# A change to a kernel

A Trainium2 kernel in raw Bass. Each change is traced through the code before it is run; then its result is given, and at the end why.

## The inputs

From the reference program:

~~~python
kernel_name = 'mk_xattn_ffn_d1_seqx_r4_39b0d5'
~~~

The reference program's inputs, by name, type and shape:

~~~text
x: float32 [2, 1024, 256]
ctx_1024: float32 [2, 64, 256]
fside_BxS2_0: float32 [2, 64]
L0_xattn_in_proj_weight: float32 [768, 256]
L0_xattn_in_proj_bias: float32 [768]
L0_xattn_out_proj_weight: float32 [256, 256]
L0_xattn_out_proj_bias: float32 [256]
L0_ffn_gate_w: float32 [8, 256]
L0_ffn_expert_bias: float32 [8]
L0_ffn_w1: float32 [8, 256, 704]
L0_ffn_w2: float32 [8, 704, 256]
L0_ffn_w3: float32 [8, 256, 704]
~~~

## The kernel

This version passes the check below. Parts that the changes do not touch are left out, as marked.

~~~python
from contextlib import ExitStack
import concourse.bass as bass
from concourse import mybir
ALU = mybir.AluOpType
ACT = mybir.ActivationFunctionType
F32 = mybir.dt.float32
F16 = mybir.dt.float16
I32 = mybir.dt.int32
AX = mybir.AxisListType
P = 128
LN_EPS = 1e-5
TINY = 1.2e-38
def xattn_moe(nc, x, ctx_in, abundance, w_in, b_in, w_out, b_out, gate_w, expert_bias, w1, w2, w3, out):
    B, N, D = x.shape
    S2 = ctx_in.shape[1]
    HD = 16
    H = D // HD
    E, _, F = w1.shape
    KD = D // P
# ... lines 20 to 22 left out
    T = B * UT
    TOK = B * N
    SL = H * S2
    HS = SL // 2
# ... lines 27 to 31 left out
    HALF = W13 + W2H
    WE = 2 * HALF
    FH = F // 2
    XR = D + E
    assert B == 2 and KD == 2 and E == 8 and UT == 8 and KF == 6 and FL == P // 2
    with ExitStack() as stack:
        def sb(name, shape, dt=F32):
            return stack.enter_context(nc.sbuf_tensor(name, shape, dt))
# ... lines 40 to 47 left out
        ARENA = T * D + B * KD * SL
        arena = sb("arena", [P, ARENA])
        stage = [[sb(f"stage_w13_{i}", [P, W13]) for i in range(2)], [sb(f"stage_w2_{i}", [P, W2H]) for i in range(2)]]
        class Region:
            def __init__(self, base, start=0):
                self.base, self.at = base, start
            def __call__(self, cols, dt=F32):
                words = cols if dt != F16 else (cols + 1) // 2
                assert self.at + words <= self.base.shape[-1], (self.at, words)
                a = self.base[:, self.at:self.at + words]
                self.at += words
# ... lines 59 to 66 stand in the diff
        probT = [take(SL) for _ in range(2)]
        xn = [sb(f"xn{i}", [P, D]) for i in range(2)]
        xn2 = [sb(f"xn2{i}", [P, D]) for i in range(2)]
        take = Region(arena)
        oneh_b = take(T * TOPK * P, F16).rearrange("p (n s) -> p n s", s=P)
        oneh_a = take(T * TOPK * J).rearrange("p (n j) -> p n j", j=J)
        val_a = take(T * TOPK * (J + 1), F16).rearrange("p (n j) -> p n j", j=J + 1)
        count_w = take(E * T).rearrange("p (e t) -> p e t", e=E)
        assert take.at <= T * D
        take = Region(arena, T * D)
# ... lines 77 to 91 left out
        take = Region(arena)
# ... lines 93 to 107 left out
        ones16 = sb("ones16", [P, P], F16)
# ... lines 109 to 118 left out
        gateT = sb("gateT", [P, KD, E])
        woT = sb("woT", [P, KD, D])
        v_blk = sb("v_blk", [P, B, 8, 2 * NOUT])
        beta = sb("beta", [P, B, SL], F16)
        bo16 = sb("bo16", [P, D], F16)
        ebias = sb("ebias", [P, E])
        take = Region(w_hi[:, 3 * WE:(E - 1) * WE].bitcast(F32))
        prep = take(6 * D).rearrange("p (r d) -> p r d", r=6)
        wo_n = take(2 * D).rearrange("p (r d) -> p r d", r=2)
# ... lines 128 to 134 stand in the diff
        rows6 = take(P)[0:6]
        cols6 = take(6)
        bias_qk, ab_col = cols6[:, 0:4], cols6[:, 4:6]
        bq_blk = take(2 * 8).rearrange("p (c h) -> p c h", c=2)
        bv_row = take(D)[0:1]
        take = Region(w_lo[:, 3 * WE:(E - 1) * WE].bitcast(F32))
        bo_all = take(D)
        ab_log = take(B)
        ab_mask = take(B)
        bias_sum = take(B * H)
        bias_rest = take(B * H)
# ... lines 146 to 148 left out
        head_mask = take(8)
        zero_rows = take(D)
        FIRST = 4
        REST = T - FIRST
# ... lines 153 to 155 left out
        rsw = sb("rsw", [P, 3 * FIRST])
        rsw1 = sb("rsw1", [P, 3 * (T - FIRST)])
        st2 = sb("st2", [P, 6])
# ... lines 159 to 166 stand in the diff
        oT = sb("oT", [P, KD * P])
        xn2T = sb("xn2T", [P, KD * P])
        logits = sb("logits", [P, T, E])
        sel16 = sb("sel16", [P, T, E], F16)
        bank = [stack.enter_context(nc.psum_tensor(f"bank{i}", [P, 512], F32)) for i in range(2)]
# ... lines 172 to 185 stand in the diff
            get_idx gat0 gat1 put_idx put_done sc_tmp sc_ready gt_ps gt_hi gt_lo h_ps silu_done h_ready ht_ps ht_hi ht_lo
            y_ps y_ready copied carried_dve carried_pool""".split()
# ... lines 188 to 205 left out
        PIECES = [(0, g, kind, g) for g in range(2) for kind in range(2)]
# ... lines 207 to 222 left out
        def piece_columns(n):
            e, g, kind, _ = PIECES[n]
# ... lines 225 to 228 left out
        def here(t, lag):
            return t is None or 0 <= t - lag < T
# ... lines 231 to 240 left out
        def rsqrt(eng, r, v, ve, w, w2, chain, base):
# ... lines 242 to 251 left out
            scalar_op(r.bitcast(I32), ve.bitcast(I32), -0.5, float(0x5F3759DF), ALU.mult, ALU.add)
            go(eng.tensor_tensor(w, r, r, ALU.mult))
            go(eng.tensor_tensor(w, w, ve, ALU.mult))
            scalar_op(w2, w, 0.375, -1.25, ALU.mult, ALU.add)
            go(eng.tensor_tensor(w2, w2, w, ALU.mult))
            scalar_op(w2, w2, 1.875, None, ALU.add)
            go(eng.tensor_tensor(r, r, w2, ALU.mult))
            go(eng.tensor_tensor(w, r, r, ALU.mult))
            go(eng.tensor_tensor(w, w, ve, ALU.mult))
            scalar_op(w2, w, -0.5, 1.5, ALU.mult, ALU.add)
            go(eng.tensor_tensor(r, r, w2, ALU.mult))
# ... lines 263 to 270 stand in the diff
        def _(sp):
            sp.dma_start(ctx_n, ctx_in.rearrange("b s d -> (b s) d")).then_inc(s["ctx_load"], 16)
            w_in_v = w_in.rearrange("(r p) d -> p r d", p=P)
            sp.dma_start(prep[:, 2:6, :], w_in_v[:, 2:6, :]).then_inc(s["wkv_load"], 16)
            sp.dma_start(prep[:, 0:2, :], w_in_v[:, 0:2, :]).then_inc(s["wq_load"], 16)
            sp.dma_start(wo_n, w_out.rearrange("(r p) d -> p r d", p=P)).then_inc(s["wo_load"], 16)
            sp.wait_ge(s["wkv_load"], 16)
            for b in range(B):
                sp.dma_start(xs[:, b:T:2, :], x[b].rearrange("(u p) d -> p u d", p=P)).then_inc(s[f"x_load{b}"], 16)
            def load(n, kind=None, expert=None):
                if kind is None:
# ... lines 282 to 289 left out
                dst, loaded = stage[kind][buf], w_loads[kind][buf]
                if kind == 0:
                    src = (w1, w3)[g][e]
                    src = src.rearrange("(k p) f -> p k f", p=P) if expert is None else src.rearrange("e (k p) f -> p (e k) f", p=P)
                    sp.dma_start(dst.rearrange("p (k f) -> p k f", k=KD), src).then_inc(loaded, 16)
                    return
                src = w2[e] if expert is None else w2[e].rearrange("e f d -> (e f) d")
                c0 = g * KF // 2 * P
                full = KF // 2 - 1
                sp.dma_start(dst[:, 0:full * D].rearrange("p (c d) -> p c d", c=full),
                             src[c0:c0 + full * P, :].rearrange("(c p) d -> p c d", p=P)).then_inc(loaded, 16)
                c0 += full * P
                for r in range(2):
                    rows = c0 + r * FL if g == 0 else c0
                    sp.dma_start(dst[r * FL:(r + 1) * FL, full * D:W2H], src[rows:rows + FL, :]).then_inc(loaded, 16)
# ... lines 305 to 309 left out
            def step(u, par, t):
# ... lines 311 to 320 left out
                if here(t, 2):
# ... lines 322 to 327 left out
                    sp.wait_ge(s["x2_ready"], bt + 1)
# ... lines 329 to 349 left out
        def _(pool):
# ... lines 351 to 364 left out
            const(pool.affine_select(out=head_mask[:, :], in_=head_mask[:, :], compare_op=ALU.is_ge, fill=0.0,
                                     base=0, pattern=[[-HD, 8]], channel_multiplier=1))
            const(pool.affine_select(out=head_mask[:, :], in_=head_mask[:, :], compare_op=ALU.is_ge, fill=0.0,
                                     base=HD - 1, pattern=[[HD, 8]], channel_multiplier=-1))
            const(pool.memset(key_diag[:, :], 0.0))
            for half in range(2):
                const(pool.affine_select(out=key_diag[:, :], in_=key_diag[:, :], compare_op=ALU.not_equal, fill=1.0,
                                         base=-half * S2, pattern=[[-1, S2]], channel_multiplier=1))
            const(pool.memset(low_rows[:, :], -1.0))
            const(pool.memset(low_rows[0:S2, :], 0.0))
            const(pool.memset(shares16[:, :], 2.0 / P))
# ... lines 376 to 386 stand in the diff
                            allow_small_or_imprecise_dtypes=True))
            for b in range(B):
# ... lines 389 to 399 left out
            pool.wait_ge(s["bias_parts"], 1)
            for b in range(B):
                pool.tensor_tensor(beta[:, b, :].rearrange("p (h s) -> p h s", h=H),
                                   bias16[:, b * H:(b + 1) * H, None].broadcast_to([P, H, S2]),
                                   key_diag[:, None, :].broadcast_to([P, H, S2]), ALU.mult).then_inc(s["beta_s"], 1)
            def weights_low(number, staged, cols):
                pool.wait_ge(s["whi"], number + 1)
                pool.tensor_tensor(w_lo[:, cols], staged[:, :], w_hi[:, cols], ALU.subtract).then_inc(s["wlo"], 1)
# ... lines 408 to 412 left out
            def step(u, par, t):
                tt = 2 * u + par
                if t == 1:
                    pool.wait_ge(s["ln1_mv"], T)
# ... lines 417 to 436 left out
            pool.wait_ge(s["score_st"], 16 * B)
# ... lines 438 to 449 left out
            def step(j, par):
                static = isinstance(j, int)
# ... lines 452 to 470 left out
        def _(act):
            act.dma_start(rows6[0:4, :], b_in[0:4 * P].rearrange("(r p) -> r p", p=P)).then_inc(s["row_loads"], 16)
            for r in range(2):
                act.dma_start(rows6[4:6, r * S2:(r + 1) * S2], abundance).then_inc(s["row_loads"], 16)
# ... lines 475 to 480 left out
            def weights_high(cols, count, kind, buf):
                loads = 16 if kind == 0 else 48
                act.wait_ge(w_loads[kind][buf], loads * (count + 1))
                act.activation(w_hi[:, cols], stage[kind][buf][:, :], ACT.Copy).then_inc(s["whi"], 1)
            def piece_high(n):
                weights_high(piece_columns(n), rank(n)[0], *PIECES[n][2:])
            act.wait_ge(s["ab_floor"], 1)
            act.activation(ab_log[:, :], ab_log[:, :], ACT.Ln).then_inc(s["ab_log_s"], 1)
            act.wait_ge(s["wkT_ps"], 1)
            act.activation(wkT, sc_ps[0][:, 0:KD * D].rearrange("p (k n) -> p k n", k=KD), ACT.Copy).then_inc(s["wkT_sb"], 1)
# ... lines 491 to 496 stand in the diff
            for b in range(B):
                act.wait_ge(s["v_ps"], b + 1)
                act.wait_ge(s["ab_mask_s"], 1)
                for r in range(2):
                    rows = slice(r * S2, (r + 1) * S2)
                    act.activation(v_blk[rows, b, :, r * NOUT:r * NOUT + HD],
                                   v_bank(b)[rows, :].rearrange("p (j r d) -> p j r d", j=8, r=2)[:, :, r, :], ACT.Identity,
# ... lines 504 to 521 stand in the diff
                    act.wait_ge(s["exp_in"], 1)
                    act.activation(r_small[1][:, 0:EARLY, :], r_small[1][:, 0:EARLY, :], ACT.Exp).then_inc(s["exp_out"], 1)
                if here(t, 1):
                    act.wait_ge(s["ssub"], tt)
                    act.activation(prob[1 - par], prob[1 - par], ACT.Exp).then_inc(s["p_exp"], 1)
                if t == 0:
# ... lines 528 to 534 stand in the diff
                    if t is None or bt >= 1:
                        act.wait_ge(s["logit_ps"], bt)
                    act.activation(xn2T[:, :], pt_ps2[:, 0:KD * P], ACT.Copy).then_inc(s["x2t_sb"], 1)
                if t is None:
# ... lines 539 to 541 left out
                if here(t, 2):
                    bt = tt - 2
                    act.wait_ge(s["ot_ps"], bt + 1)
# ... lines 545 to 550 stand in the diff
                        act.wait_ge(s["pt_ps"], 2 * bt + c + 1)
                        act.activation(probT[1 - par][:, c * HS:(c + 1) * HS], pt_ps2[:, c * HS:(c + 1) * HS], ACT.Copy)\
                            .then_inc(s["pt_sb"], 1)
                if t is not None:
# ... lines 555 to 557 left out
            act.wait_ge(s["pt_ps"], 2 * T)
# ... lines 559 to 564 left out
            def rows_high(j, par):
# ... lines 566 to 568 left out
                act.activation(gT_hi[par], bk6[:, 0:KD * P], ACT.Copy).then_inc(s["gt_hi"], 1)
            rows_high(0, 0)
            def step(j, par):
                static = isinstance(j, int)
                if not static or j < J:
# ... lines 574 to 583 left out
                    act.activation(hT_hi[par], hT_ps, ACT.Copy).then_inc(s["ht_hi"], 1)
            expert_steps(act, step)
        @block.vector
        def _(dve):
            def link(ins):
                n_d[0] += 1
                ins.then_inc(s["prep_dve"], 1)
                dve.wait_ge(s["prep_dve"], n_d[0])
            n_d = [0]
            dve.wait_ge(s["cols_ps"], 1)
            dve.tensor_copy(cols6, pt_ps2[:, 0:6]).then_inc(s["cols_sb"], 1)
            dve.wait_ge(s["cols_sb"], 1)
            dve.tensor_scalar(ab_log[:, :], ab_col, TINY, None, ALU.max).then_inc(s["ab_floor"], 1)
            dve.tensor_scalar(ab_mask[:, :], ab_col, 0.0, None, ALU.is_gt).then_inc(s["ab_mask_s"], 1)
            dve.wait_ge(s["consts"], N_CONST_EARLY)
            for c in range(2):
                dve.tensor_scalar(bq_blk[:, c, :], head_mask[:, :], bias_qk[:, c:c + 1], None, ALU.mult)\
                    .then_inc(s["bq_s"], 1)
            dve.wait_ge(s["ctxT_ps"], 1)
            for k in range(KD):
                dve.tensor_copy(ctxD[:, k],
                                bk6[:, k * P:(k + 1) * P].rearrange("p (b s) -> p b s", b=B)[:, :, None, :]
                                .broadcast_to([P, B, 2, S2])).then_inc(s["ctx_sb"], 1)
            dve.wait_ge(s["gT_ps"], 1)
            dve.tensor_copy(gateT[:, :, :], bk7[:, 0:KD * E].rearrange("p (k e) -> p k e", k=KD)).then_inc(s["gT_sb"], 1)
            for c in range(2):
                dve.wait_ge(s["kT_ps"], c + 1)
# ... lines 611 to 620 stand in the diff
                                   bk6[:, 0:B * H].rearrange("p (b n) -> p b n", b=B),
                                   ab_log[:, :, None].broadcast_to([P, B, H]), ALU.add))
            link(dve.tensor_copy(bias16, bias_sum))
            link(dve.scalar_tensor_tensor(out=bias_rest, in0=bias16, scalar=low_rows[:, 0:1], in1=bias_sum,
                                          op0=ALU.mult, op1=ALU.add))
            dve.tensor_copy(bias16, bias_rest).then_inc(s["bias_parts"], 1)
            def first_stats(tt):
                if tt < B:
                    dve.wait_ge(s[f"x_load{tt}"], 16)
                dve.bn_stats(st_all[:, tt, :], xs[:, tt, :]).then_inc(s["ln1_stats"], 1)
            def first_moments(a, b):
# ... lines 632 to 644 stand in the diff
            dve.wait_ge(s["ln1_mv"], FIRST)
            rsqrt(dve, rs_all[:, 0:FIRST], mv_all[:, 0:FIRST, 1], rsw[:, 0:FIRST], rsw[:, FIRST:2 * FIRST],
                  rsw[:, 2 * FIRST:3 * FIRST], "ln1_rstd", 0)
            def ln1(t, tt, par):
                at = slice(tt, tt + 1) if t is not None else bass.ds(tt, 1)
                dve.tensor_scalar(xn[par][:, :], tile(t, tt), mv_all[:, at, 0], rs_all[:, at], ALU.subtract, ALU.mult)\
# ... lines 651 to 661 stand in the diff
            def rlink(ins):
                n_r[0] += 1
                ins.then_inc(s["route"], 1)
                dve.wait_ge(s["route"], n_r[0])
            score, ex, biased, rank_e, pos = r_small
            def gate_shift(a, b):
                dve.wait_ge(s["logit_sb"], b)
                rlink(dve.tensor_reduce(t_max[:, a:b], logits[:, a:b, :], AX.X, ALU.max))
                dve.tensor_tensor(ex[:, a:b, :], logits[:, a:b, :], t_max[:, a:b, None].broadcast_to([P, b - a, E]),
                                  ALU.subtract).then_inc(s["exp_in"], 1)
            def gate_scores(a, b, group):
# ... lines 673 to 675 left out
                dve.tensor_tensor(score[:, a:b, :], ex[:, a:b, :], t_sum[:, a:b, None].broadcast_to([P, b - a, E]),
                                  ALU.mult).then_inc(s["scores_in"], 1)
# ... lines 678 to 691 left out
            def step(u, par, t):
# ... lines 693 to 695 left out
                def maxima(c):
                    dve.wait_ge(s["s_ps"], 2 * tt + c + 1)
                    hh = slice(c * H // 2, (c + 1) * H // 2)
                    dve.tensor_reduce(top[:, hh], sv[:, hh, :], AX.X, ALU.max).then_inc(s["smax"], 1)
# ... lines 700 to 706 left out
                if here(t, 0):
                    if t is None or t >= 1:
                        dve.wait_ge(s["ssub"], tt)
# ... lines 710 to 718 left out
                if t == 2:
                    dve.wait_ge(s["ln1_rstd_b"], RSQRT_OPS)
                if here(t, -2):
                    dve.wait_ge(s["xt_ps"], tt + 1)
                    ln1(t, tt + 2, par)
                if here(t, 2):
                    bt = tt - 2
                    dve.wait_ge(s["o_recip"], bt + 1)
                    if t is None or bt >= 1:
                        dve.wait_ge(s["ot_ps"], bt)
# ... lines 729 to 735 stand in the diff
                    link(dve.scalar_tensor_tensor(out=bo_rest, in0=bo16[:, :], scalar=low_rows[:, 0:1], in1=bo_all,
                                                  op0=ALU.mult, op1=ALU.add))
                    dve.tensor_copy(bo16[:, :], bo_rest).then_inc(s["bo_s"], 1)
                if here(t, 0):
                    maxima(1)
                    dve.wait_ge(s["smax"], 2 * (tt + 1))
                    if t is None or t >= 2:
# ... lines 743 to 748 stand in the diff
                    dve.wait_ge(s["ln2_rstd"], (bt + 1) * RSQRT_OPS)
                    if t is None or bt >= 2:
                        dve.wait_ge(xn2_st[bp], 16 * bu)
                        dve.wait_ge(s["x2t_ps"], bt - 1)
                    dve.tensor_scalar(xn2[bp][:, :], tile(t, bt), mv2[:, 0:1], rs2[:, 0:1], ALU.subtract, ALU.mult)\
                        .then_inc(s["xn2_ready"], 1)
                if t == T + 3:
                    ranks(0, EARLY)
# ... lines 757 to 764 stand in the diff
                    bt = tt - 2
                    dve.wait_ge(s["attn_ps"], bt + 1)
                    xt = tile(t, bt)
                    dve.tensor_tensor(xt, bk6[:, KD * P:2 * KD * P], xt, ALU.add).then_inc(s["x2_ready"], 1)
                    dve.wait_ge(s["x2_ready"], bt + 1)
                    if t is None or bt >= 1:
# ... lines 771 to 802 left out
            def one_hot_b(i):
                nn = slice(i * NP // 2, (i + 1) * NP // 2)
                dve.tensor_tensor(oneh_b[:, nn, :], iota_p[:, None, :].broadcast_to([P, NP // 2, P]),
                                  pb[:, nn, None].broadcast_to([P, NP // 2, P]), ALU.is_equal).then_inc(s["oneh_ready"], 1)
# ... lines 807 to 826 left out
            dve.tensor_scalar(tile_off[:, :], tile_exp[:, :], float(WE), None, ALU.mult).then_inc(s["experts_ready"], 1)
            dve.wait_ge(s["put_ready"], 1)
            dve.wait_ge(s["experts_ready"], 1)
            def slots(j, par):
                static = isinstance(j, int)
                dve.wait_ge(gathered[par], 16 * ((j - par) // 2 + 1) if static else 8 * (j - par) + 16)
# ... lines 833 to 835 left out
                dve.tensor_tensor(score_w[:, :], gx[par][:, D:XR], oh, ALU.mult).then_inc(s["sc_tmp"], 1)
# ... lines 837 to 839 left out
                dve.tensor_tensor(gT_lo[par], bk6[:, 0:KD * P], gT_hi[par], ALU.subtract).then_inc(s["gt_lo"], 1)
            slots(0, 0)
            def step(j, par):
                static = isinstance(j, int)
                if not static or j < J:
                    for a, b, at in ((0, FH, 0), (FH, F, FH), (LC, F, F)):
                        c = a // FH
                        dve.wait_ge(s["silu_done"], 2 * j + c + 1)
                        dve.scalar_tensor_tensor(out=hid[par][:, at:at + b - a], in0=h3_ps[:, c, a - c * FH:b - c * FH],
                                                 scalar=slot_score[par][:, 0:1], in1=sil[par][:, a:b],
                                                 op0=ALU.mult, op1=ALU.mult).then_inc(s["h_ready"], 1)
                    if not static or j + 1 < J:
                        slots(j + 1, 1 - par)
                if not static or j >= 1:
# ... lines 854 to 857 left out
                    dve.tensor_copy(y_sb[q], bk7[:, 0:D]).then_inc(s["y_ready"], 1)
                if not static or j < J:
                    dve.wait_ge(s["ht_hi"], j + 1)
                    dve.tensor_tensor(hT_lo[par], hT_ps[:, 0:LC], hT_hi[par][:, 0:LC], ALU.subtract).then_inc(s["ht_lo"], 1)
                    dve.tensor_tensor(hT_hi[par][FL:P, LC:KF * P], hT_ps[FL:P, LC:KF * P], hT_hi[par][FL:P, LC:KF * P],
                                      ALU.subtract).then_inc(s["ht_lo"], 1)
            expert_steps(dve, step)
        @block.tensor
        def _(pe):
            pe.wait_ge(s["consts"], N_CONST_EARLY)
            idt = ident[:, :]
            pe.wait_ge(s["row_loads"], 16 * ROW_DMAS)
            pe.transpose(pt_ps2[:, 0:6], rows6, ident[0:6, 0:6]).then_inc(s["cols_ps"], 1)
# ... lines 871 to 873 left out
            ins.then_inc(s["ctxT_ps"], 1)
            pe.wait_ge(s["wkv_load"], 16)
            for i, done in enumerate(("wkT_ps", "wvT_ps")):
                for k in range(KD):
                    for r in range(2):
                        ins = pe.transpose(sc_ps[0][:, i * 512 + k * D + r * P:i * 512 + k * D + (r + 1) * P],
                                           prep[:, 2 + 2 * i + r, k * P:(k + 1) * P], idt)
                ins.then_inc(s[done], 1)
            for k in range(KD):
                ins = pe.transpose(bk7[:, k * E:(k + 1) * E], gate_n[:, k * P:(k + 1) * P], ident[0:E, 0:E])
            ins.then_inc(s["gT_ps"], 1)
            pe.wait_ge(s["ctx_sb"], KD)
            pe.wait_ge(s["wkT_sb"], 1)
            for c in range(2):
                for k in range(KD):
# ... lines 889 to 894 stand in the diff
                for r in range(2):
                    ins = pe.transpose(pt_ps2[:, k * D + r * P:k * D + (r + 1) * P], wo_n[:, r, k * P:(k + 1) * P], idt)
            ins.then_inc(s["woT_ps"], 1)
            pe.wait_ge(s["gT_sb"], 1)
            pe.wait_ge(s["wvT_sb"], 1)
            for b in range(B):
# ... lines 901 to 903 left out
                pe.matmul(v_bank(b), ones_row[:, :], bv_row[:, :], start=False, stop=True).then_inc(s["v_ps"], 1)
            pe.wait_ge(s["kT_sb"], 2)
            pe.wait_ge(s["bq_s"], 2)
            for b in range(B):
                for c in range(2):
# ... lines 909 to 924 stand in the diff
                    pe.wait_ge(s["xt_lo"], tt)
# ... lines 926 to 953 stand in the diff
                    bt = tt - 2
                    pe.wait_ge(s["pt_sb"], 2 * (bt + 1))
                    if t is None or bt >= 1:
# ... lines 957 to 964 stand in the diff
                    ins.then_inc(s["o_ps"], 1)
# ... lines 966 to 971 stand in the diff
                    pe.wait_ge(s["xn2_ready"], bt + 1)
                    if t is None or bt >= 1:
                        pe.wait_ge(s["x2t_sb"], bt)
                    for k in range(KD):
                        ins = pe.transpose(pt_ps2[:, k * P:(k + 1) * P], xn2[par][:, k * P:(k + 1) * P], idt)
                    ins.then_inc(s["x2t_ps"], 1)
                if here(t, 0):
                    scores_half(par, 1).then_inc(s["s_ps"], 1)
                if here(t, 2):
                    bt = tt - 2
                    pe.wait_ge(s["o_norm"], bt + 1)
                    if t is None or bt >= 1:
                        pe.wait_ge(s["x2_ready"], bt)
                    if here(t, -1):
                        pe.wait_ge(s["xt_lo"], tt + 2)
# ... lines 987 to 992 stand in the diff
                    for c in range(2):
                        if t is None or bt >= 1:
                            pe.wait_ge(s["pt_sb"], 2 * bt)
                        if c == 0 and (t is None or bt >= 3):
                            pe.wait_ge(s["x2t_sb"], bt - 2)
                        for q in range(4):
# ... lines 999 to 1004 stand in the diff
                    if t == 2:
                        pe.wait_ge(s["bo_s"], 1)
                    o = bk6[:, KD * P:2 * KD * P]
# ... lines 1008 to 1022 stand in the diff
                ins = pe.matmul(bk6[:, 0:T * E], before_half[:, :], sel16[:, :, :].rearrange("p t e -> p (t e)"),
                                start=start, stop=not start, skip_group_check=True)
                return ins
            earlier_partitions(True)
            for t in range(T - 1):
                pe.matmul(bk6[:, (t + 1) * E:T * E].rearrange("p (t e) -> p t e", e=E), ones16[:, :],
                          sel16[:, t:t + 1, :].broadcast_to([P, T - 1 - t, E]), start=False, stop=False,
# ... lines 1030 to 1050 left out
            def step(j, par):
                static = isinstance(j, int)
# ... lines 1053 to 1063 left out
                if not static or j < J:
                    pe.wait_ge(s["gt_lo"], j + 1)
                    for c in range(2):
                        for ps, half in ((h1_ps, 0), (h3_ps, 1)):
                            for k in range(KD):
                                kk = slice(k * P, (k + 1) * P)
                                cols = bass.ds(w_at + (half * HALF + k * F + c * FH), FH)
# ... lines 1071 to 1077 left out
                if not static or j >= 1:
# ... lines 1079 to 1083 left out
                    for c in range(KF):
                        off = W13 + c * D if c < KF // 2 else HALF + W13 + (c - KF // 2) * D
                        cc = slice(c * P, (c + 1) * P)
                        cols = bass.ds(w_before + off, D)
# ... lines 1088 to 1118 left out
~~~

## The check

Each version is built for the chip and then run in the instruction-level simulator with its race detector on. The run must end, and the outputs must be finite and agree with the reference within bounds. A version can fail by a data race, a semaphore race, a deadlock, NaN or inf, wrong values, a read of memory that it has not written, or a refusal by the build. The simulator fills memory that was never written with NaN and refuses most reads of bytes that still belong to an earlier tile.

## Change 1, to the kernel above

~~~diff
--- before.py
+++ after.py
@@ -59,8 +59,10 @@
                 return a if dt == F32 else a.bitcast(dt)
         take = Region(arena)
         xs = take(T * D).rearrange("p (t d) -> p t d", t=T)
-        a_hi = [take(KD * SL, F16).rearrange("p (k n) -> p k n", k=KD) for _ in range(B)]
-        a_lo = [take(KD * SL, F16).rearrange("p (k n) -> p k n", k=KD) for _ in range(B)]
+        kb_hi, kb_lo = (take(2 * B * HS, F16).rearrange("p (c b n) -> p c b n", c=2, b=B) for _ in range(2))
+        wq_hi, wq_lo = (take(KD * D, F16).rearrange("p (k n) -> p k n", k=KD) for _ in range(2))
+        xT_hi, xT_lo = take(KD * P, F16), take(KD * P, F16)
+        qT_hi, qT_lo = ([take(2 * P, F16) for _ in range(2)] for _ in range(2))
         take = Region(w_hi[:, (E - 1) * WE:E * WE].bitcast(F32))
         prob = [take(SL) for _ in range(2)]
         take = Region(w_lo[:, (E - 1) * WE:E * WE].bitcast(F32))
@@ -128,7 +130,7 @@
         ctx_n = take(D)
         wkT = take(KD * D).rearrange("p (k n) -> p k n", k=KD)
         wvT = take(KD * D).rearrange("p (k n) -> p k n", k=KD)
-        k_blk = [take(B * HS).rearrange("p (b n) -> p b n", b=B) for _ in range(2)]
+        kT_hi, kT_lo = (take(2 * B * S2, F16).rearrange("p (c b s) -> p c b s", c=2, b=B) for _ in range(2))
         ctxD = take(KD * B * P).rearrange("p (k b r s) -> p k b r s", k=KD, b=B, r=2)
         kT = take(2 * B * P).rearrange("p (c b r s) -> p c b r s", c=2, b=B, r=2)
         gate_n = take(D)[0:E]
@@ -159,8 +161,6 @@
         mv2 = sb("mv2", [P, 2])
         rs2 = sb("rs2", [P, 1])
         rsw2 = sb("rsw2", [P, 3])
-        xT_hi = [sb(f"xThi{i}", [P, KD * P], F16) for i in range(2)]
-        xT_lo = [sb(f"xTlo{i}", [P, KD * P], F16) for i in range(2)]
         top = sb("top", [P, H])
         o_inv = sb("o_inv", [P, H])
         o_sb = sb("o_sb", [P, D])
@@ -172,14 +172,13 @@
         sc_ps = [stack.enter_context(nc.psum_tensor(f"sc{i}", [P, 1024], F32)) for i in range(2)]
         pt_ps2 = stack.enter_context(nc.psum_tensor("ptps", [P, 1024], F32))
         bk6, bk7 = bank
-        LG = 288
         h1_ps = sc_ps[0][:, :].rearrange("p (c n) -> p c n", c=2)[:, :, 0:FH]
         h3_ps = sc_ps[1][:, :].rearrange("p (c n) -> p c n", c=2)[:, :, 0:FH]
         hT_ps = pt_ps2[:, 0:KF * P]
         names = """consts ctx_load wkv_load wq_load wo_load row_loads bo_load eb_load x_load0 x_load1 w_loads00 w_loads01 w_loads10 w_loads11 xn2_st0 xn2_st1 x2_st0 x2_st1 score_st zero_st
-            cols_ps cols_sb ctxT_ps ctx_sb wkT_ps wkT_sb wvT_ps wvT_sb woT_ps woT_sb gT_ps gT_sb kT_ps kT_sb kblk0 kblk1
-            v_ps v_sb a_ps a_hi_s a_lo_s ab_floor ab_mask_s ab_log_s bq_s bias_ps prep_dve bias_parts beta_s bo_s
-            ln1_stats ln1_mv ln1_rstd ln1_rstd_b xn_ready xt_ps xt_hi xt_lo s_ps smax ssub p_exp pt_ps pt_sb
+            cols_ps cols_sb ctxT_ps ctx_sb wkT_ps wkT_sb wvT_ps wvT_sb woT_ps woT_sb gT_ps gT_sb kT_ps kT_sb kT16 kb_dve kb_pool wqT_ps wq_hi_s wq_lo_s
+            v_ps v_sb ab_floor ab_mask_s ab_log_s bq_s bias_ps prep_dve bias_parts beta_s bo_s
+            ln1_stats ln1_mv ln1_rstd ln1_rstd_b xn_ready xt_ps xt_hi xt_lo q_ps q_hi_s q_lo_s s_ps smax ssub p_exp pt_ps pt_sb
             o_ps o_recip o_norm ot_ps ot_sb attn_ps x2_ready ln2_stats ln2_mv ln2_rstd xn2_ready
             x2t_ps x2t_sb logit_ps logit_sb whi wlo
             route exp_in exp_out silu_table scores_in selected prefix_ps oneh_ready slots_ps get_ready put_ready experts_ready
@@ -263,8 +262,6 @@
             assert n[0] == RSQRT_OPS
         def v_bank(b):
             return bk7[:, 0:D] if b == 0 else pt_ps2[:, 512:512 + D]
-        def a_bank(n):
-            return sc_ps[n // 2 % 2][:, n % 2 * 512:n % 2 * 512 + HS]
         assert J % 2 == 1
         block = stack.enter_context(nc.Block())
         @block.sync
@@ -376,11 +373,12 @@
             const(pool.memset(v_blk[:, :, :, :], 0.0))
             const(pool.memset(zero_rows[:, :], 0.0))
             assert n_c[0] == N_CONST_EARLY
-            pool.wait_ge(s["kT_sb"], 2)
+            pool.wait_ge(s["kT16"], 2)
             for c in range(2):
-                pool.tensor_tensor(k_blk[c][:, 1, :].rearrange("p (h s) -> p h s", h=8),
-                                   kT[:, c, 1, 0:1, :].broadcast_to([P, 8, S2]),
-                                   head_mask[:, :, None].broadcast_to([P, 8, S2]), ALU.mult).then_inc(s["kblk1"], 1)
+                for dst, src in ((kb_hi, kT_hi), (kb_lo, kT_lo)):
+                    pool.tensor_tensor(dst[:, c, 1, :].rearrange("p (h s) -> p h s", h=8),
+                                       src[:, c, 1:2, :].broadcast_to([P, 8, S2]),
+                                       head_mask[:, :, None].broadcast_to([P, 8, S2]), ALU.mult).then_inc(s["kb_pool"], 1)
             const(pool.iota(iota_p[:, :], pattern=[[1, P]], base=0, channel_multiplier=0,
                             allow_small_or_imprecise_dtypes=True))
             const(pool.iota(pad_row[:, :], pattern=[[0, 1]], base=TOK + 1, channel_multiplier=1,
@@ -491,6 +489,9 @@
             act.wait_ge(s["wvT_ps"], 1)
             act.activation(wvT, sc_ps[0][:, 512:512 + KD * D].rearrange("p (k n) -> p k n", k=KD), ACT.Copy)\
                 .then_inc(s["wvT_sb"], 1)
+            act.wait_ge(s["wqT_ps"], 1)
+            act.activation(wq_hi, sc_ps[0][:, 0:KD * D].rearrange("p (k n) -> p k n", k=KD), ACT.Copy)\
+                .then_inc(s["wq_hi_s"], 1)
             act.wait_ge(s["woT_ps"], 1)
             act.activation(woT[:, :, :], pt_ps2[:, 0:2 * D].rearrange("p (k n) -> p k n", k=2), ACT.Copy)\
                 .then_inc(s["woT_sb"], 1)
@@ -504,18 +505,20 @@
                                    scale=ab_mask[rows, b:b + 1]).then_inc(s["v_sb"], 1)
                     act.activation(v_blk[rows, b, :, r * NOUT + HD:(r + 1) * NOUT],
                                    ab_mask[rows, b:b + 1, None].broadcast_to([S2, 8, 1]), ACT.Copy).then_inc(s["v_sb"], 1)
-            for n in range(8):
-                b, c, k = n // 4, n // 2 % 2, n % 2
-                act.wait_ge(s["a_ps"], n + 1)
-                act.activation(a_hi[b][:, k, c * HS:(c + 1) * HS], a_bank(n), ACT.Copy).then_inc(s["a_hi_s"], 1)
-            def tokens_high(tt, par, static):
+            def tokens_high(tt):
                 act.wait_ge(s["xt_ps"], tt + 1)
-                if not static or tt >= 2:
+                if not isinstance(tt, int) or tt >= 1:
+                    act.wait_ge(s["q_ps"], tt)
+                act.activation(xT_hi, bk6[:, 0:KD * P], ACT.Copy).then_inc(s["xt_hi"], 1)
+            def queries_high(tt, par):
+                act.wait_ge(s["q_ps"], tt + 1)
+                if not isinstance(tt, int) or tt >= 2:
                     act.wait_ge(s["s_ps"], 2 * (tt - 1))
-                act.activation(xT_hi[par][:, :], bk6[:, 0:KD * P], ACT.Copy).then_inc(s["xt_hi"], 1)
+                act.activation(qT_hi[par], bk7[:, 0:2 * P], ACT.Copy).then_inc(s["q_hi_s"], 1)
             for n in range(2):
                 piece_high(n)
-            tokens_high(0, 0, True)
+            tokens_high(0)
+            queries_high(0, 0)
             def step(u, par, t):
                 tt = 2 * u + par
                 if t == T + 2:
@@ -528,7 +531,7 @@
                     for n in range(2, 4):
                         piece_high(n)
                 if here(t, -1):
-                    tokens_high(tt + 1, 1 - par, t is not None)
+                    tokens_high(tt + 1)
                 if here(t, 4):
                     bt = tt - 4
                     act.wait_ge(s["x2t_ps"], bt + 1)
@@ -545,6 +548,8 @@
                     if t is None or bt >= 1:
                         act.wait_ge(s["attn_ps"], bt)
                     act.activation(oT[:, :], bk6[:, KD * P:2 * KD * P], ACT.Copy).then_inc(s["ot_sb"], 1)
+                if here(t, -1):
+                    queries_high(tt + 1, 1 - par)
                 if here(t, 1):
                     bt = tt - 1
                     for c in range(2):
@@ -611,10 +616,18 @@
                 dve.tensor_scalar(kT[:, c].rearrange("p b r s -> p (b r s)"), sc_ps[1][:, c * 512:c * 512 + B * P],
                                   bias_qk[:, 2 + c:3 + c], HD ** -0.5, ALU.add, ALU.mult).then_inc(s["kT_sb"], 1)
             dve.wait_ge(s["kT_sb"], 2)
+            dve.tensor_copy(kT_hi, kT[:, :, :, 0, :]).then_inc(s["kT16"], 1)
+            dve.wait_ge(s["kT16"], 1)
+            dve.tensor_tensor(kT_lo, kT[:, :, :, 0, :], kT_hi, ALU.subtract).then_inc(s["kT16"], 1)
+            dve.wait_ge(s["kT16"], 2)
             for c in range(2):
-                dve.tensor_tensor(k_blk[c][:, 0, :].rearrange("p (h s) -> p h s", h=8),
-                                  kT[:, c, 0, 0:1, :].broadcast_to([P, 8, S2]),
-                                  head_mask[:, :, None].broadcast_to([P, 8, S2]), ALU.mult).then_inc(s["kblk0"], 1)
+                for dst, src in ((kb_hi, kT_hi), (kb_lo, kT_lo)):
+                    dve.tensor_tensor(dst[:, c, 0, :].rearrange("p (h s) -> p h s", h=8),
+                                      src[:, c, 0:1, :].broadcast_to([P, 8, S2]),
+                                      head_mask[:, :, None].broadcast_to([P, 8, S2]), ALU.mult).then_inc(s["kb_dve"], 1)
+            dve.wait_ge(s["wq_hi_s"], 1)
+            dve.tensor_tensor(wq_lo, sc_ps[0][:, 0:KD * D].rearrange("p (k n) -> p k n", k=KD), wq_hi, ALU.subtract)\
+                .then_inc(s["wq_lo_s"], 1)
             dve.wait_ge(s["bias_ps"], 1)
             dve.wait_ge(s["ab_log_s"], 1)
             link(dve.tensor_tensor(bias_sum.rearrange("p (b n) -> p b n", b=B),
@@ -632,13 +645,8 @@
                 dve.wait_ge(s["ln1_stats"], b)
                 for tt in range(a, b):
                     dve.bn_aggr(mv_all[:, tt, :], st_all[:, tt, :]).then_inc(s["ln1_mv"], 1)
-            for n in range(8):
-                b, c, k = n // 4, n // 2 % 2, n % 2
-                dve.wait_ge(s["a_hi_s"], n + 1)
-                dve.tensor_tensor(a_lo[b][:, k, c * HS:(c + 1) * HS], a_bank(n), a_hi[b][:, k, c * HS:(c + 1) * HS],
-                                  ALU.subtract).then_inc(s["a_lo_s"], 1)
-                if n % 2:
-                    first_stats(n // 2)
+            for tt in range(FIRST):
+                first_stats(tt)
             def tile(t, tt):
                 return xs[:, tt, :] if t is not None else xs[:, bass.ds(tt, 1), :].rearrange("p u d -> p (u d)")
             first_moments(0, FIRST)
@@ -651,11 +659,16 @@
                     .then_inc(s["xn_ready"], 1)
             ln1(0, 0, 0)
             ln1(1, 1, 1)
-            def tokens_low(tt, par):
+            def queries_low(tt, par):
+                dve.wait_ge(s["q_hi_s"], tt + 1)
+                dve.tensor_tensor(qT_lo[par], bk7[:, 0:2 * P], qT_hi[par], ALU.subtract)\
+                    .then_inc(s["q_lo_s"], 1)
+            def tokens_low(tt):
                 dve.wait_ge(s["xt_hi"], tt + 1)
-                dve.tensor_tensor(xT_lo[par][:, :], bk6[:, 0:KD * P], xT_hi[par][:, :], ALU.subtract)\
+                dve.tensor_tensor(xT_lo, bk6[:, 0:KD * P], xT_hi, ALU.subtract)\
                     .then_inc(s["xt_lo"], 1)
-            tokens_low(0, 0)
+            tokens_low(0)
+            queries_low(0, 0)
             for tt in range(FIRST, FIRST + 4):
                 first_stats(tt)
             n_r = [0]
@@ -729,7 +742,7 @@
                     dve.tensor_tensor(o_sb[:, :].rearrange("p (h n) -> p h n", h=H), ov[:, :, 0:HD],
                                       o_inv[:, :, None].broadcast_to([P, H, HD]), ALU.mult).then_inc(s["o_norm"], 1)
                 if here(t, -1):
-                    tokens_low(tt + 1, 1 - par)
+                    tokens_low(tt + 1)
                 if t == 1:
                     dve.wait_ge(s["bo_load"], 16)
                     link(dve.tensor_copy(bo16[:, :], bo_all))
@@ -743,6 +756,8 @@
                         dve.wait_ge(s["pt_ps"], 2 * (tt - 1))
                     dve.tensor_tensor(prob[par].rearrange("p (h n) -> p h n", h=H), sv,
                                       top[:, :, None].broadcast_to([P, H, S2]), ALU.subtract).then_inc(s["ssub"], 1)
+                if here(t, -1):
+                    queries_low(tt + 1, 1 - par)
                 if here(t, 3):
                     bu, bp = back(u, par, 3)
                     bt = tt - 3
@@ -757,8 +772,10 @@
                 if here(t, 4):
                     bt = tt - 4
                     dve.wait_ge(s["logit_ps"], bt + 1)
+                    if here(t, 2):
+                        dve.wait_ge(s["attn_ps"], tt - 1)
                     lo = logits[:, bt, :] if t is not None else logits[:, bass.ds(bt, 1), :].rearrange("p u e -> p (u e)")
-                    dve.tensor_copy(lo, bk7[:, LG:LG + E]).then_inc(s["logit_sb"], 1)
+                    dve.tensor_copy(lo, bk6[:, 0:E]).then_inc(s["logit_sb"], 1)
                 if t == T + 1:
                     gate_shift(0, EARLY)
                 if here(t, 2):
@@ -889,6 +906,11 @@
                     ins = pe.matmul(sc_ps[1][:, c * 512:c * 512 + B * P], wkT[:, k, c * P:(c + 1) * P],
                                     ctxD[:, k].rearrange("p b r s -> p (b r s)"), start=k == 0, stop=k == KD - 1)
                 ins.then_inc(s["kT_ps"], 1)
+            pe.wait_ge(s["wq_load"], 16)
+            for k in range(KD):
+                for r in range(2):
+                    ins = pe.transpose(sc_ps[0][:, k * D + r * P:k * D + (r + 1) * P], prep[:, r, k * P:(k + 1) * P], idt)
+            ins.then_inc(s["wqT_ps"], 1)
             pe.wait_ge(s["wo_load"], 16)
             pe.wait_ge(s["cols_sb"], 1)
             for k in range(KD):
@@ -909,16 +931,6 @@
                     ins = pe.matmul(bk6[:, b * H + c * 8:b * H + (c + 1) * 8], kT[:, c, b].rearrange("p r s -> p (r s)"),
                                     bq_blk[:, c, :], start=True, stop=True)
             ins.then_inc(s["bias_ps"], 1)
-            pe.wait_ge(s["wq_load"], 16)
-            pe.wait_ge(s["kblk0"], 2)
-            for n in range(8):
-                b, c, k = n // 4, n // 2 % 2, n % 2
-                if n == 4:
-                    pe.wait_ge(s["kblk1"], 2)
-                if n >= 4:
-                    pe.wait_ge(s["a_lo_s"], n - 3)
-                pe.matmul(a_bank(n), prep[:, c, k * P:(k + 1) * P], k_blk[c][:, b, :], start=True, stop=True)\
-                    .then_inc(s["a_ps"], 1)
             def x_transpose(tt, par):
                 pe.wait_ge(s["xn_ready"], tt + 1)
                 if not isinstance(tt, int) or tt >= 1:
@@ -926,28 +938,40 @@
                 for k in range(KD):
                     ins = pe.transpose(bk6[:, k * P:(k + 1) * P], xn[par][:, k * P:(k + 1) * P], idt)
                 ins.then_inc(s["xt_ps"], 1)
+            def queries(tt):
+                pe.wait_ge(s["xt_lo"], tt + 1)
+                for c in range(2):
+                    o = bk7[:, c * P:(c + 1) * P]
+                    cc = slice(c * P, (c + 1) * P)
+                    for k in range(KD):
+                        kk = slice(k * P, (k + 1) * P)
+                        pe.matmul(o, wq_hi[:, k, cc], xT_hi[:, kk], start=k == 0, stop=False)
+                        pe.matmul(o, wq_hi[:, k, cc], xT_lo[:, kk], start=False, stop=False)
+                        ins = pe.matmul(o, wq_lo[:, k, cc], xT_hi[:, kk], start=False, stop=k == KD - 1)
+                ins.then_inc(s["q_ps"], 1)
             def scores_half(par, c):
                 o = sc_ps[par][:, c * HS:(c + 1) * HS]
-                cols = slice(c * HS, (c + 1) * HS)
-                first = True
-                for k in range(KD):
-                    kk = slice(k * P, (k + 1) * P)
-                    for l, r in ((xT_hi, a_hi), (xT_hi, a_lo), (xT_lo, a_hi)):
-                        pe.matmul(o, l[par][:, kk], r[par][:, k, cols], start=first, stop=False)
-                        first = False
-                return pe.matmul(o, ones16[:, :], beta[:, par, cols], start=False, stop=True)
+                cc = slice(c * P, (c + 1) * P)
+                pe.matmul(o, qT_hi[par][:, cc], kb_hi[:, c, par, :], start=True, stop=False)
+                pe.matmul(o, qT_hi[par][:, cc], kb_lo[:, c, par, :], start=False, stop=False)
+                pe.matmul(o, qT_lo[par][:, cc], kb_hi[:, c, par, :], start=False, stop=False)
+                return pe.matmul(o, ones16[:, :], beta[:, par, c * HS:(c + 1) * HS], start=False, stop=True)
             pe.wait_ge(s["bias_parts"], 1)
             x_transpose(0, 0)
+            pe.wait_ge(s["wq_lo_s"], 1)
+            pe.wait_ge(s["v_sb"], 2 * B)
+            queries(0)
             def step(u, par, t):
                 tt = 2 * u + par
                 if here(t, 0):
-                    pe.wait_ge(s["xt_lo"], tt + 1)
+                    pe.wait_ge(s["q_lo_s"], tt + 1)
                     if t is None or t >= 2:
                         pe.wait_ge(s["ssub"], tt - 1)
                     elif t == 0:
-                        pe.wait_ge(s["a_lo_s"], 8)
+                        pe.wait_ge(s["kb_dve"], 4)
                         pe.wait_ge(s["beta_s"], 1)
                     elif t == 1:
+                        pe.wait_ge(s["kb_pool"], 4)
                         pe.wait_ge(s["beta_s"], 2)
                     scores_half(par, 0).then_inc(s["s_ps"], 1)
                 if here(t, 2):
@@ -957,8 +981,8 @@
                         pe.wait_ge(s["o_norm"], bt)
                     else:
                         pe.wait_ge(s["v_sb"], 4 * B)
-                    if t is None or t >= 5:
-                        pe.wait_ge(s["logit_sb"], tt - 4)
+                    if here(t, 0):
+                        pe.wait_ge(s["q_lo_s"], tt + 1)
                     for j in range(8):
                         ins = pe.matmul(bk7[:, j * 2 * NOUT:(j + 1) * 2 * NOUT], probT[par][:, j * P:(j + 1) * P],
                                         v_blk[:, par, j, :], start=True, stop=True)
@@ -966,6 +990,8 @@
                 if here(t, -1):
                     if t is None or t >= 3:
                         pe.wait_ge(s["x2_ready"], tt - 2)
+                    if t is None or t >= 5:
+                        pe.wait_ge(s["logit_sb"], tt - 4)
                     x_transpose(tt + 1, 1 - par)
                 if here(t, 4):
                     bt = tt - 4
@@ -987,6 +1013,8 @@
                     for k in range(KD):
                         ins = pe.transpose(bk6[:, (KD + k) * P:(KD + k + 1) * P], o_sb[:, k * P:(k + 1) * P], idt)
                     ins.then_inc(s["ot_ps"], 1)
+                if here(t, -1):
+                    queries(tt + 1)
                 if here(t, 1):
                     bt = tt - 1
                     pe.wait_ge(s["p_exp"], bt + 1)
@@ -999,6 +1027,17 @@
                             j = 4 * c + q
                             ins = pe.transpose(pt_ps2[:, j * P:(j + 1) * P], prob[1 - par][:, j * P:(j + 1) * P], idt)
                         ins.then_inc(s["pt_ps"], 1)
+                if here(t, 4):
+                    bt = tt - 4
+                    pe.wait_ge(s["x2t_sb"], bt + 1)
+                    if here(t, 2):
+                        pe.wait_ge(s["ot_sb"], tt - 1)
+                    if t is None or bt >= 1:
+                        pe.wait_ge(s["logit_sb"], bt)
+                    for k in range(KD):
+                        ins = pe.matmul(bk6[:, 0:E], xn2T[:, k * P:(k + 1) * P], gateT[:, k, :],
+                                        start=k == 0, stop=k == KD - 1)
+                    ins.then_inc(s["logit_ps"], 1)
                 if here(t, 2):
                     bt = tt - 2
                     pe.wait_ge(s["ot_sb"], bt + 1)
@@ -1008,15 +1047,6 @@
                     for k in range(KD):
                         pe.matmul(o, oT[:, k * P:(k + 1) * P], woT[:, k, :], start=k == 0, stop=False)
                     pe.matmul(o, shares16[:, :], bo16[:, :], start=False, stop=True).then_inc(s["attn_ps"], 1)
-                if here(t, 4):
-                    bt = tt - 4
-                    pe.wait_ge(s["x2t_sb"], bt + 1)
-                    if t is None or bt >= 1:
-                        pe.wait_ge(s["logit_sb"], bt)
-                    for k in range(KD):
-                        ins = pe.matmul(bk7[:, LG:LG + E], xn2T[:, k * P:(k + 1) * P], gateT[:, k, :],
-                                        start=k == 0, stop=k == KD - 1)
-                    ins.then_inc(s["logit_ps"], 1)
             attention_steps(pe, step)
             pe.wait_ge(s["selected"], 2)
             def earlier_partitions(start):
~~~

### Trace

**Step 1. Inventory.**
- Arena: `a_hi`/`a_lo` go. `kb_hi/lo`, `wq_hi/lo`, single `xT_hi/lo` and double `qT_hi/lo` come in.
- Prep region: `k_blk` becomes `kT_hi/kT_lo`. The separate `xThi/xTlo` tensors go.
- `LG` goes. The semaphore names lose 5 and gain 9.
- Pool: builds the b=1 key blocks (`kb_pool`).
- ACT: `wq_hi`, `tokens_high`, `queries_high`.
- DVE: `kT16`, `kb_dve`, `wq_lo`, `queries_low`, and the logit copy from `bk6[:, 0:E]` with an `attn_ps` wait.
- PE: wq transposes into `sc_ps[0]`, `queries` into `bk7[0:256]`, a new scores form, logits moved to bk6 ahead of the attention projection.

**Step 2. Space.** H=16 and S2=64 give SL=1024, HS=512. The new words are kb 2·1024, wq 2·256, xT 2·128 and qT 4·128, total 3328. The arena leaves B·KD·SL = 4096 after `xs`, so it fits. The key share of the prep region (`k_blk`, now `kT_hi/kT_lo`) shrinks from 2048 to 256 words.

**Step 3. Algebra.** The wq transposes give `sc_ps[0][i, k*D + o]`. `queries` uses `wq_hi[:, k, cc]` as stationary (contract i, output o) and `xT` as moving, so bk7 holds q transposed, [o, token]. The scores contract o within block c against keys masked per head. The key already carries its bias and `HD ** -0.5`, and the query bias stays in `beta`. Three hi/lo products are kept, so the error is far below fp16 rounding.

**Step 4. Preamble order.** Do the wq transposes overwrite unread data in bank 0 of `sc_ps[0]`? PE has already passed `wkT_sb`, and wvT sits in the other bank. ACT raises `wq_hi_s`, DVE subtracts and raises `wq_lo_s`, and PE waits for it before `queries(0)`. The slices of `kT16`, `kb_dve` (4) and `kb_pool` (4) have matching shapes, and the counts agree with 2 c × 2 sources.

**Step 5. bk7 at the start.** `v_bank(0)` is `bk7[0:256]`. Each b gives 2 r × 2 = 4 `v_sb` increments, and PE waits for `2 * B` = 4, which is all of b=0. Bank 1 of `pt_ps2` still holds b=1. The removed `a_lo_s` wait covered it; now `q_lo_s` ≥ 1 follows `queries_high(0)`, which ACT runs after every v activation.

**Step 6. bk7 in the loop.** At step t, PE runs the o matmuls after `q_lo_s` ≥ tt+1, then the o transposes after `o_norm` ≥ bt+1, then `queries(tt+1)`. Tile 0: q is in bk7, `q_lo_s`=1 is awaited, then `queries(1)`. Step 8: the o matmuls for tile 6 wait for `q_lo_s` ≥ 9, and `queries(9)` comes after `o_norm` ≥ 7. At t=T no q is outstanding. bk7 is exclusive throughout.

**Step 7. Buffer reuse.** `xT_hi` of tile n waits for `q_ps` ≥ n, so `queries(n-1)` has read it. `qT_hi[par]` of tile n waits for `s_ps` ≥ 2(n-1), so tile n-2's scores are done. The low halves chain behind the high ones.

**Step 8. Cycle.** ACT's `queries_high` follows its `ot_sb` copy; PE issues the o transposes, then `queries`, and needs `ot_sb` only later. DVE's `queries_low` precedes its `logit_ps`/`attn_ps` waits. PE's logits need `x2t_sb` and `ot_sb`, both earlier on ACT. No loop of waits appears.

**Step 9. bk6 in a middle step, tt=8.** Logits of tile 4 go to `bk6[0:8]`. `xT` of tile 9 lies there, but `xt_lo` ≥ 10 has been awaited. ACT's read of columns 256–511 is closed by `ot_sb` ≥ 7, and the previous DVE add by `x2_ready` ≥ 6 before the o transposes. The projection then writes bk6; DVE's logit copy waits for `attn_ps` ≥ 7. The transpose of tile 10, in step 9, waits for `logit_sb` ≥ 5. At t=T-1 no x transpose occurs, but `o_norm` and `x2_ready` come after the logit copy in DVE's strict FIFO.

**Step 10. bk6 at the tail.** T=16. At t=17, PE does the projection of tile 15 (`attn_ps`=16). DVE at t=17 runs, in order: xn2 of tile 14 (`xn2_ready`=15), the logit copy of tile 13 (`logit_sb`=14), `gate_shift` (`exp_in`=1), then `tensor_tensor(xt, bk6[:, KD * P:2 * KD * P], xt, ALU.add)` with `x2_ready`=16.

PE at t=18 has only `here(t, 4)` with bt=14. Its waits are `xn2_ready` ≥ 15, `x2t_sb` ≥ 14, then `x2t_sb` ≥ 15 and `logit_sb` ≥ 14. The `ot_sb` wait is skipped since `here(18, 2)` is false, and the o-transpose block with its `x2_ready` wait is absent too. All these DVE values are raised before the add.

**Step 11. Does ACT close it?** ACT at t=18 waits for `exp_in` ≥ 1 and runs Exp, then waits for `x2t_ps` ≥ 15 and `logit_ps` ≥ 14. `exp_in` also precedes the add. So nothing orders DVE's read of `bk6[256:512]` against PE's write of `bk6[0:8]`. The columns differ, but the bank and partitions are the same; the Trainium skill's PSUM page says that such a pair collides at disjoint columns too. By timing, Exp plus the x2t copy probably outlasts the add, yet no semaphore states it. Before the change logits used bk7, so this pair did not exist.

**Step 12. Last logits.** At t=19, `xn2_ready` ≥ 16 depends on the tile 15 add, so that one is ordered.

**Step 13. Weighing.** Data flow, space and waits hold in prologue and middle. The one open place is t=T+2, a bank pair in bk6 without an ordering edge. A detector that asks for ordering by bank reports it; one that compares bytes or actual overlap in time may let it through. Forecast: a data race on bk6 at the tail, with a pass as the near alternative.

Verdict before the run: it fails with a data race (chance of passing: 46 in 100).

### Result

The version failed with a data race.

~~~text
PsumBankConflict: PSUM bank conflict (core 0): PE WRITE(bank0) and the earlier DVE READ(bank0) both use PSUM bank 0, partitions 0-31, and nothing orders them: the earlier instruction is DVE instruction #273 and engine PE is only synchronized with DVE instructions through #272.
Prior Instruction I-1901 : DVE TensorTensor wait:S[attn_ps]>=16 out=[dt.float32@arena_set+3840:[[8192, 128], [1, 256]]] in=[dt.float32@bank0_set+256:[[512, 128], [1, 256]], dt.float32@arena_set+3840:[[8192, 128], [1, 256]]] op=AluOpType.add  update:S[x2_ready]++1
Current Instruction I-2941 :  PE Matmult wait:S[logit_sb]>=14 out=[dt.float32@bank0_set:[[512, 128], [1, 8]]] in=[dt.float32@gateT_set:[[16, 128], [1, 8]], dt.float32@xn2T_set:[[256, 128], [1, 128]]] start_tensor_calc=True stop_tensor_calc=False tile_size=(128, 128) tile_position=(0, 0) 
~~~

## Trying a fix

Steps 10 and 11 found it: I-1901 is the tile 15 add (DVE instruction #273, `x2_ready` to 16), and I-2941 is the tile 14 logit matmul behind `logit_sb` ≥ 14. PE knows DVE only through #272, so it needs `x2_ready` ≥ 16.

~~~diff
--- before.py
+++ after.py
@@ -1033,4 +1033,6 @@
                     if here(t, 2):
                         pe.wait_ge(s["ot_sb"], tt - 1)
+                    else:
+                        pe.wait_ge(s["x2_ready"], T)
                     if t is None or bt >= 1:
                         pe.wait_ge(s["logit_sb"], bt)
~~~

The new wait acts only at t = 18 and 19. DVE raises `x2_ready` to 16 at t=17, once `attn_ps` reaches 16, which PE issued in its own step 17, so no cycle arises. Earlier steps order the previous add through the o or x transposes, and the DVE queue orders the other bk6 readers. The remaining risk is a fault hidden behind this one, likely in arena or weight-region reuse in left-out lines; a pass is the likelier outcome. Chance of passing: 84 in 100.

The patched version passed the check.

The run confirms that one wait makes the kernel pass; the patched version was not run on a chip. It cures the fault: PE now starts tile 14's logits only after tile 15's add, and that overlap is given up. At t = 19 the wait is already met. The forecast's "the DVE queue orders the other bk6 readers" is too wide: ACT's `oT` read is ordered by `ot_sb`. Its fear about left-out lines was a guess, and no such fault showed.

## Why change 1 failed

The deciding rule, which the message applies and the Trainium skill's page on PSUM states, is ordering per bank and quadrant, whatever the columns. Before the change the logits sat in `bk7[:, LG:LG + E]`, a different bank from the add's operand, so it did no harm that the o-transpose block with its `x2_ready` wait is absent at t = 18. That page measures wrong reads when such accesses overlap, so a chip could put bad values in `xs` whenever the two coincide. Whether they would coincide there was not tested.

The trace in hindsight. The forecast of a data race was right, and steps 10 and 11 decided it. Recounted, the 3328 of 4096 arena words, the five names lost and nine gained, and the tail values of step 10 hold. Step 11's "probably outlasts the add" is a timing guess on which the finding does not rest. The result settles the doubt of step 13: the detector asks for order by bank, not by bytes. The patched version differs from the failing one by the added wait alone, which supports the closures of steps 5 to 9 as far as the simulator checks.

To carry over. When a PSUM result moves into a bank that another engine still reads or writes in the same quadrants, even at other columns, trace every step, and above all the drain steps in which guards such as `here(t, 2)` go false, and check that a wait still covers the last such access.
